# A change to a kernel

A Trainium2 kernel in raw Bass. Each change is traced through the code before it is run; then its result is given, and at the end why.

## The inputs

From the reference program:

~~~python
kernel_name = 'mk_early_fusion_d2_tok_img1024_r4_3ce176'
~~~

The reference program's inputs, by name, type and shape:

~~~text
x: float32 [8, 64, 256, 4]
txt: float32 [8, 32, 256]
L0_tok_Wq_w: float32 [64, 64]
L0_tok_Wq_b: float32 [64]
L0_tok_Wk_w: float32 [64, 64]
L0_tok_Wk_b: float32 [64]
L0_tok_Wv_w: float32 [64, 64]
L0_tok_Wv_b: float32 [64]
L0_tok_w_bias: float32 [256, 256]
L0_tok_out_w: float32 [256, 256]
L0_tok_out_b: float32 [256]
L0_tok_ln_g: float32 [256]
L0_tok_ln_b: float32 [256]
L0_tok_local_mask: bool [256, 256]
L0_attn_W_Q: float32 [512, 256]
L0_attn_W_K: float32 [512, 256]
L0_attn_W_V: float32 [512, 256]
L0_attn_W_g_w: float32 [512, 256]
L0_attn_W_g_b: float32 [512]
L0_attn_W_O: float32 [256, 512]
L0_attn_decay_log: float32 [8]
L0_ffn_weight: float32 [256, 256]
L1_attn_w_qkv: float32 [768, 256]
L1_attn_w_conv1: float32 [256]
L1_ffn_gate_w: float32 [8, 256]
L1_ffn_W1: float32 [8, 384, 256]
L1_ffn_W2: float32 [8, 256, 192]
L1_ffn_Ws1: float32 [768, 256]
L1_ffn_Ws2: float32 [256, 384]
~~~

## The kernel

This version passes the check below. Parts that the changes do not touch are left out, as marked.

~~~python
from contextlib import ExitStack
import concourse.bass as bass
from concourse import mybir
F32 = mybir.dt.float32
F32R = mybir.dt.float32r
BF16 = mybir.dt.bfloat16
U8 = mybir.dt.uint8
U32 = mybir.dt.uint32
ALU = mybir.AluOpType
ACT = mybir.ActivationFunctionType
AX = mybir.AxisListType
P = 128
B, F, L, H0 = 8, 64, 256, 4
TXT = 32
D = 256
T = L + TXT
NT = 3
TP = NT * P
ROWS = (P, P, TXT)
NQ = P // TXT
NI = B * T // P
NGR = NI // NT
HA, DK = 8, 64
QR = P // (HA // 2)
DA = HA * DK
E, HE, HS = 8, 192, 384
# ... lines 27 to 31 left out
FC = D // P
WIDTHS = (T, T - P, 2 * TXT)
SCORE_COLS = sum(WIDTHS)
def ge(eng, sem, value):
    if isinstance(value, int) and value <= 0:
        return
    eng.wait_ge(sem, value)
class Steps:
    def __init__(self, eng, sem, start):
        self.eng, self.sem, self.n = eng, sem, start
    def __call__(self, ins):
        self.n = self.n + 1
        ins.then_inc(self.sem, 1)
# ... lines 45 to 61 left out
def token_mixer(nc, g, ins):
    with ExitStack() as ctx:
        def sb(name, shape, dt=F32):
            return ctx.enter_context(nc.sbuf_tensor(name, shape, dt))
        def sem(name):
            return ctx.enter_context(nc.semaphore(name))
        ps = g["ps"]
        hres = g["hres"]
        ident, gam = g["ident"], g["gam"]
# ... lines 71 to 87 left out
        yt = sb("a_yt", [P, FC, L])
# ... lines 89 to 125 left out
        hi_done = sem("a_hi_done")
# ... lines 127 to 142 left out
        def _(sp):
# ... lines 144 to 156 left out
            sp.dma_start(draw[:], row_broadcast(ins["decay_log"], HA)).then_inc(gam_in, 16)
            for i, n in enumerate("qkv"):
                sp.dma_start(wqkv[0:F, i * F:(i + 1) * F], ins[f"w{n}_t"]).then_inc(w_in, 16)
                sp.dma_start(wqkv[F:F + 1, i * F:(i + 1) * F],
                             ins[f"b{n}"].rearrange("(a n) -> a n", a=1)).then_inc(w_in, 16)
            sp.dma_start(ewt[:], ins["w_bias_t"].rearrange("(s p) t -> p s t", p=P)).then_inc(ew_in, 16)
            sp.dma_start(mask8[:], ins["mask_t"].rearrange("(s p) t -> p s t", p=P)).then_inc(ew_in, 16)
            sp.dma_start(outb[:], row_broadcast(ins["out_b"], D)).then_inc(ln_in, 16)
            sp.dma_start(outw[:], ins["out_w"].rearrange("(c p) n -> p c n", p=P)).then_inc(ln_in, 16)
            sp.dma_start(lng[:], row_broadcast(ins["ln_g"], D)).then_inc(ln_in, 16)
            sp.dma_start(lnb[:], row_broadcast(ins["ln_b"], D)).then_inc(ln_in, 16)
            load_flat(0)
            load_x(1)
            for i, n in enumerate(("W_Q_t", "W_K_t", "W_V_t", "W_g_t")):
                sp.dma_start(stage[:, :, i * DA:(i + 1) * DA],
                             ins[n].rearrange("(c p) n -> p c n", p=P)).then_inc(attw_in, 16)
# ... lines 173 to 178 left out
            sp.dma_start(g["wo"][:], ins["W_O_t"].rearrange("(c p) n -> p c n", p=P)).then_inc(later_in, 16)
            for e in range(E):
                sp.dma_start(g["w1raw"][:, :, e * 2 * HE:(e + 1) * 2 * HE],
                             ins["W1_t"][e].rearrange("(c p) n -> p c n", p=P)).then_inc(later_in, 16)
                sp.dma_start(g["w2"][:, :, e, :],
                             ins["W2_t"][e].rearrange("(c p) n -> p c n", p=HE // 2)).then_inc(later_in, 16)
            sp.dma_start(g["w1raw"][:, :, E * 2 * HE:],
                         ins["Ws1_t"].rearrange("(c p) n -> p c n", p=P)).then_inc(later_in, 16)
            sp.dma_start(g["ws2"][:], ins["Ws2_t"].rearrange("(c p) n -> p c n", p=P)).then_inc(later_in, 16)
# ... lines 188 to 234 left out
            def step(b, s1, s2, s3):
                if s1:
                    qkv_products(b + 2)
                if s3:
                    turn(b)
                if s2:
                    sums(b + 1)
                if s3:
                    project(b)
            skewed(pe, step)
        @block.scalar
        def _(act):
# ... lines 247 to 265 left out
            def copy_yt(b):
                act.wait_ge(turned, b + 1)
                ge(act, out_done, b)
                nc.scalar.copy(yt[:].rearrange("p c l -> p (c l)"), ps[:, 6, :]).then_inc(yt_done, 1)
            def step(b, s1, s2, s3):
                if s3:
                    copy_yt(b)
                if s1:
                    exps(b + 2)
                if s3:
                    if isinstance(b, int) and b == 0:
                        act.wait_ge(attw_in, 16 * 4)
                    nc.scalar.copy(part_of(g["wa_hi"], b), part_of(stage, b)).then_inc(hi_done, 1)
            skewed(act, step)
        @block.vector
        def _(dve):
# ... lines 282 to 284 left out
            step(nc.vector.tensor_scalar(gam[:], gam[:], 1.0, None, ALU.add))
# ... lines 286 to 296 left out
            def divide(b):
                step = Steps(dve, y_steps, b * 2 + 2)
                dve.wait_ge(nd_done, b + 1)
                step(nc.vector.scalar_tensor_tensor(out=den[:], in0=eq[:, b % 2], scalar=1.0,
                                                    in1=ps[:, 4:6, D:2 * D], op0=ALU.add, op1=ALU.mult))
# ... lines 302 to 304 left out
            def norm(b):
# ... lines 306 to 309 left out
                nc.vector.tensor_tensor(hp[:].rearrange("p t f -> p (t f)"), ps[:, 7, :],
                                        xb[:].rearrange("p t f -> p (t f)"), ALU.add).then_inc(hp_done, 1)
                dve.wait_ge(hp_done, b + 1)
                for t in range(2):
                    last = nc.vector.bn_stats(stats[:, t, :], hp[:, t, :])
                step(last)
                nc.vector.memset(tick[:], 0.0)
                for t in range(2):
                    last = nc.vector.bn_aggr(mv[:, t, :], stats[:, t, :])
                step(last)
                nc.vector.tensor_scalar(ve[:], mv[:, :, 1:2], LN_EPS, None, ALU.add).then_inc(var_done, 1)
                dve.wait_ge(rstd_done, b + 1)
                ge(dve, gain_steps, 2 * b)
                for t in range(2):
                    last = nc.vector.tensor_scalar(hn[:, t, :], hp[:, t, :], mv[:, t, 0:1], rstd[:, t, :],
                                                   ALU.subtract, ALU.mult)
                last.then_inc(hn_done, 1)
            def step(b, s1, s2, s3):
                if s1:
                    weigh(b + 2)
                if s2:
                    divide(b + 1)
                if s3:
                    norm(b)
            skewed(dve, step)
        @block.gpsimd
        def _(pool):
# ... lines 337 to 340 left out
            for i in range(2 * B, NI):
                first = (i - 2 * B) * NQ
                pool.dma_start(hres[:, i, :], ins["txt"][first:first + NQ].rearrange("q r f -> (q r) f")
                               ).then_inc(txt_in, 16)
            def add_bias(b):
# ... lines 346 to 349 left out
                nc.gpsimd.tensor_tensor(xb[:], xfl[:], twice(outb), ALU.add).then_inc(xb_done, 1)
# ... lines 351 to 354 left out
            def gain(b):
# ... lines 356 to 358 left out
                nc.gpsimd.tensor_tensor(hres[:, bass.ds(b * 2, 2), :] if not isinstance(b, int) else
                                        hres[:, b * 2:b * 2 + 2, :], hn[:], twice(lnb),
                                        ALU.add).then_inc(gain_steps, 1)
            def split(b):
                pool.wait_ge(hi_done, b + 1)
                nc.gpsimd.tensor_tensor(part_of(g["wa_lo"], b), part_of(stage, b),
                                        part_of(g["wa_hi"], b).bitcast(F32), ALU.subtract)
            add_bias(0)
            nc.gpsimd.memset(g["decay"][:, :, SCORE_COLS - 2 * TXT:SCORE_COLS - TXT], 0.0)
            for h in range(HA):
                pool.wait_ge(decay_set, h + 1)
                nc.gpsimd.affine_select(out=g["decay"][:, h, 0:T], in_=g["decay"][:, h, 0:T],
# ... lines 371 to 373 left out
                nc.gpsimd.tensor_copy(g["decay"][:, h, T:T + P + TXT],
                                      g["decay"][:, h, 0:P + TXT]).then_inc(pool_done, 1)
                nc.gpsimd.tensor_copy(g["decay"][:, h, SCORE_COLS - TXT:SCORE_COLS],
                                      g["decay"][:, h, 0:TXT]).then_inc(pool_done, 1)
# ... lines 378 to 389 left out
def setup(nc, g):
    with ExitStack() as ctx:
# ... lines 392 to 394 left out
        def _(pool):
            nc.gpsimd.memset(g["mhalf"][:], -0.5)
            nc.gpsimd.memset(g["ident"][:], 0.0).then_inc(zeroed, 1)
            pool.wait_ge(zeroed, 1)
            nc.gpsimd.affine_select(out=g["ident"][:], in_=g["ident"][:], compare_op=ALU.not_equal,
                                    fill=1.0, base=0, pattern=[[-1, P]],
                                    channel_multiplier=1).then_inc(g["ident_ready"], 1)
def norm_stats(nc, step, tiles, stats, mv, ve, tick, var_done):
    for t, tile in enumerate(tiles):
        last = nc.vector.bn_stats(stats[:, t, :], tile)
    step(last)
    nc.vector.memset(tick[:], 0.0)
    for t in range(len(tiles)):
        last = nc.vector.bn_aggr(mv[:, t, :], stats[:, t, :])
    step(last)
    nc.vector.tensor_scalar(ve[:, 0:len(tiles)], mv[:, 0:len(tiles), 1:2], LN_EPS, None, ALU.add).then_inc(var_done, 1)
def text_rows(b):
    return slice(TXT * (b % NQ), TXT * (b % NQ) + TXT)
def text_tile(b):
    return 2 * B + b // NQ
def split_products(nc, out, x_hi, x_lo, w_hi, w_lo, start, stop):
    nc.tensor.matmul(out, x_hi, w_hi, start=start, stop=False)
    nc.tensor.matmul(out, x_hi, w_lo, start=False, stop=False)
    return nc.tensor.matmul(out, x_lo, w_hi, start=False, stop=stop)
def linear_attention(nc, g):
    with ExitStack() as ctx:
        def sb(name, shape, dt=F32):
            return ctx.enter_context(nc.sbuf_tensor(name, shape, dt))
        def sem(name):
            return ctx.enter_context(nc.semaphore(name))
        ps, hres, ident = g["ps"], g["hres"], g["ident"]
        wa_hi, wa_lo = g["wa_hi"], g["wa_lo"]
        NP = HA // 2
        NG = 3 * NP // 2
        AW = SCORE_COLS
        stats = sb("b_stats", [P, NT, 6])
        mv = sb("b_mv", [P, NT, 2])
        ve = sb("b_ve", [P, NT, 1])
        rstd = sb("b_rstd", [P, NT, 1])
        tick = sb("b_tick", [P, 1])
# ... lines 435 to 452 stand in the diff
        bg = sb("b_bg", [P, NP])
        pick = sb("b_pick", [P, P])
        spread = sb("b_spread", [P, P])
        bias_in = sem("b_bias_in")
        pick_set = sem("b_pick_set")
        tables_done = sem("b_tables_done")
# ... lines 459 to 463 left out
        hi_done = sem("b_hi_done")
# ... lines 465 to 471 left out
        v_done = sem("b_v_done")
        v_read = sem("b_v_read")
# ... lines 474 to 483 left out
        y_done = sem("b_y_done")
        y_hi_done = sem("b_y_hi_done")
        y_lo_done = sem("b_y_lo_done")
        wo_done = sem("b_wo_done")
# ... lines 488 to 493 stand in the diff
        @block.sync
        def _(sp):
            for j in range(NP):
                sp.dma_start(bg[:, j:j + 1], g["W_g_b"].rearrange("(j p a) -> j p a", p=P, a=1)[j]
                             ).then_inc(bias_in, 16)
        @block.tensor
        def _(pe):
            pe.wait_ge(pick_set, 3)
            nc.tensor.transpose(ps[:, 7, 0:P], pick[:], ident[:]).then_inc(tables_done, 1)
            def turn_x(b):
                pe.wait_ge(xn_done, b + 1)
                ge(pe, lo_done, b)
                q = text_rows(b)
# ... lines 507 to 529 stand in the diff
                        pe.wait_ge(phi_done, NP * b + (1, 2, 4)[i - 3])
                    for k in range(2):
                        cols = 2 * i + k
                        cols += 0 if i < NP else NP
                        cols = slice(cols * P, (cols + 1) * P)
                        for fc in range(FC):
                            mm = split_products(nc, ps[:, group(i) + k, 0:T], wa_hi[:, fc, cols],
                                                wa_lo[:, fc, cols], x_hi[:, fc, 0:T], x_lo[:, fc, 0:T],
                                                fc == 0, fc == FC - 1)
                    mm.then_inc(qk_done if i < NP else gate_done, 1)
            def denominators(b):
                pe.wait_ge(gate_read, 2 * (b + 1))
                pe.wait_ge(qz_done, NP * (b + 1))
                for j in range(NP):
                    rows = slice(QR * j, QR * j + QR)
                    mm = nc.tensor.matmul(ps[rows, 5, 0:T], pick[:, rows], z[:, j, :], start=True, stop=True)
                mm.then_inc(den_done, 1)
            def spread_out(b):
                for half in range(2):
                    pe.wait_ge(rd_done, 2 * b + half + 1)
                    cols = slice(half * T // 2, (half + 1) * T // 2)
                    for j in range(NP):
                        rows = slice(QR * j, QR * j + QR)
                        mm = nc.tensor.matmul(ps[:, 2 + j, cols], spread[rows, :], rd[rows, cols],
# ... lines 554 to 556 left out
            def scores(b, j):
                if j == 0:
                    pe.wait_ge(lo_done, b + 1 if b == B - 1 else b + 2)
                elif j == 1:
                    pe.wait_ge(sg_done, 2 * (b + 1))
                else:
                    pe.wait_ge(masked, NP * b + j - 1)
# ... lines 564 to 572 stand in the diff
                mm.then_inc(score_done, 1)
# ... lines 574 to 588 stand in the diff
            def attend(b):
                scores(b, 0)
                scores(b, 1)
                for j in range(NP):
                    values(b, j)
                    if j + 2 < NP:
                        scores(b, j + 2)
            def output(b, t):
# ... lines 597 to 607 stand in the diff
                    attend(b)
                if s2:
                    projections(b + 1)
                if s3:
                    output(b, 0)
                if s2:
                    if b == -1:
                        pe.wait_ge(tables_done, 2)
                    denominators(b + 1)
                if s1:
                    turn_x(b + 2)
                if s3:
# ... lines 620 to 627 stand in the diff
            act.wait_ge(tables_done, 1)
            nc.scalar.copy(spread[:], ps[:, 7, 0:P]).then_inc(tables_done, 1)
# ... lines 630 to 640 stand in the diff
                    nc.scalar.activation(ex[:, i % 2], ps[:, group(i):group(i) + 2, 0:T], ACT.Exp
                                         ).then_inc(exp_done, 1)
                for i in range(NP, NG):
                    act.wait_ge(gate_done, 2 * b + i - NP + 1)
                    if i == NP:
                        ge(act, y_done, NP * b)
                    for k in range(2):
                        j = 2 * (i - NP) + k
                        last = nc.scalar.activation(sg[:, j, :], ps[:, group(i) + k, 0:T], ACT.Sigmoid,
                                                    bias=bg[:, j:j + 1])
                    last.then_inc(gate_read, 1)
# ... lines 652 to 664 stand in the diff
                if s2:
                    evacuate(b + 1)
                if s1:
                    split_x(b + 2)
            unrolled(step, B)
        @block.vector
        def _(dve):
            step = Steps(dve, pick_set, 0)
            for r in range(2):
                rows = slice(r * DK, (r + 1) * DK)
                last = nc.vector.tensor_copy(gpair[rows, :],
                                             g["gam"][rows, :].rearrange("p (j r) -> p j r", r=2)[:, :, r])
# ... lines 677 to 682 stand in the diff
            def norm(b):
                step = Steps(dve, ln_steps, 2 * b)
                tiles = [hres[:, 2 * b + t, :] for t in range(2)]
                if b % NQ == 0:
                    tiles.append(hres[:, text_tile(b), :])
                norm_stats(nc, step, tiles, stats, mv, ve, tick, var_done)
                dve.wait_ge(rstd_done, b + 1)
                ge(dve, x_turned, b)
                for t, tile in enumerate(tiles):
                    last = nc.vector.tensor_scalar(xn[:, t, :] if t < 2 else xn_text[:], tile, mv[:, t, 0:1],
                                                   rstd[:, t, :], ALU.subtract, ALU.mult)
                last.then_inc(xn_done, 1)
# ... lines 695 to 706 stand in the diff
                    ge(dve, num_done, NP * b + j - 1)
                    nc.vector.tensor_tensor(a[:, j % 2], ps[:, bank(j):bank(j) + 2, 0:AW],
                                            g["decay"][:, 2 * j:2 * j + 2, :], ALU.mult).then_inc(masked, 1)
                    if j > 0:
                        take(b, j - 1)
                take(b, NP - 1)
            def phi(b):
                for i in range(NP):
# ... lines 715 to 719 left out
                    nc.vector.scalar_tensor_tensor(out=qk[:, 2 * i:2 * i + 2, 0:T],
                                                   in0=ps[:, group(i):group(i) + 2, 0:T], scalar=0.0,
                                                   in1=ex[:, i % 2], op0=ALU.max,
                                                   op1=ALU.add).then_inc(phi_done, 1)
                dve.wait_ge(phi_done, NP * (b + 1))
                ge(dve, den_done, b)
                for j in range(NP):
                    nc.vector.tensor_tensor_scan(z[:, j, :], gpair[:, j:j + 1].to_broadcast([P, T]),
                                                 qk[:, NP + j, 0:T], 0.0, ALU.mult, ALU.add
                                                 ).then_inc(z_done, 1)
                for j in range(NP // 2, NP):
                    dve.wait_ge(z_done, NP * b + j + 1)
                    nc.vector.tensor_tensor(z[:, j, :], z[:, j, :], qk[:, j, 0:T], ALU.mult
# ... lines 733 to 739 stand in the diff
                dve.wait_ge(den_done, b + 1)
                ge(dve, spread_done, 2 * b)
                step(nc.vector.tensor_scalar(rd[:], ps[:, 5, 0:T], ATT_EPS, None, ALU.add))
                for half in range(2):
                    cols = slice(half * T // 2, (half + 1) * T // 2)
                    nc.vector.reciprocal(rd[:, cols], rd[:, cols]).then_inc(rd_done, 1)
            def divide(b):
                dve.wait_ge(gate_read, 2 * (b + 1))
                for i in range(2):
# ... lines 749 to 761 stand in the diff
                if s1:
                    norm(b + 2)
                if s3:
                    split_y(b)
                if s2:
                    phi(b + 1)
                    invert(b + 1)
# ... lines 769 to 779 stand in the diff
            def step(b, s1, s2, s3):
                if s1:
                    pool.wait_ge(var_done, b + 3)
                    n = NT if (b + 2) % NQ == 0 else 2
                    nc.gpsimd.tensor_tensor(rstd[:, 0:n], ve[:, 0:n],
                                            g["mhalf"][:, 0:n].rearrange("p (t a) -> p t a", a=1),
                                            ALU.pow).then_inc(rstd_done, 1)
                if s2:
                    for j in range(NP // 2):
                        pool.wait_ge(z_done, NP * (b + 1) + j + 1)
                        nc.gpsimd.tensor_tensor(z[:, j, :], z[:, j, :], qk[:, j, 0:T], ALU.mult
                                                ).then_inc(qz_done, 1)
                if b == -1:
                    pool.wait_ge(tables_done, 2)
                    nc.gpsimd.tensor_copy(wo_hi[:], g["wo"][:]).then_inc(tables_done, 1)
                    pool.wait_ge(tables_done, 3)
                    nc.gpsimd.tensor_tensor(wo_lo[:], g["wo"][:], wo_hi[:].bitcast(F32), ALU.subtract
                                            ).then_inc(tables_done, 1)
            unrolled(step, B)
def feed_forward(nc, g, ins):
    with ExitStack() as ctx:
        def sb(name, shape, dt=F32):
            return ctx.enter_context(nc.sbuf_tensor(name, shape, dt))
        def sem(name):
            return ctx.enter_context(nc.semaphore(name))
        ps, hres, ident = g["ps"], g["hres"], g["ident"]
# ... lines 806 to 838 left out
        x_hi = sb("c_x_hi", [P, FC, TP], F32R)
        x_lo = sb("c_x_lo", [P, FC, TP], F32R)
# ... lines 841 to 862 left out
        hi_done = sem("c_hi_done")
# ... lines 864 to 882 left out
        def tiles(k):
# ... lines 884 to 886 left out
        def tiles_of(b):
            return [hres[:, i, :] for i in range(NT * b, NT * b + NT)]
# ... lines 889 to 893 left out
        def _(sp):
            for n, t in (("hadamard", hraw), ("ffn_w", wf), ("Wq1", wq1)):
                sp.dma_start(t[:], ins[n].rearrange("(c p) n -> p c n", p=P)).then_inc(w_in, 16)
            for c in range(FC):
                sp.dma_start(w1c[:, c:c + 1], ins["w_conv1"].rearrange("(c p a) -> c p a", p=P, a=1)[c]
                             ).then_inc(w_in, 16)
            for n, t in (("Wk1_t", g["wk_t"]), ("Wv1", g["wv"]), ("Wv1_t", g["wv_t"]), ("gate_t", g["gate"])):
                sp.dma_start(t[:], ins[n].rearrange("(c p) n -> p c n", p=P)).then_inc(later_in, 16)
            sp.wait_ge(later_in, 16 * 4)
        @block.tensor
        def _(pe):
# ... lines 905 to 918 left out
            def turn_x(b):
                pe.wait_ge(xn_done, b + 1)
                ge(pe, hi_done, b)
                ge(pe, lo_done, b)
                for fc in range(FC):
                    for t in range(NT):
                        mm = nc.tensor.transpose(ps[:, fc, t * P:(t + 1) * P],
                                                 xn[:, t, fc * P:(fc + 1) * P], ident[:])
                mm.then_inc(x_turned, 1)
            def rotate(b):
                pe.wait_ge(hi_done, b + 1)
                pe.wait_ge(lo_done, b + 1)
                ge(pe, q_done, b)
                for t in range(NT):
                    for fc in range(FC):
                        for n, x in enumerate((x_hi, x_lo)):
# ... lines 935 to 959 left out
            def step(b, s1, s2, s3, s4):
                if s2:
                    if b == -2:
                        weights()
                        pe.wait_ge(ternt_ready, 4)
                    rotate(b + 2)
                if s4:
                    agent_sums(b)
                if s2:
                    turn_q(b + 2)
                if s1:
                    turn_x(b + 3)
                if s2:
                    ternary(b + 2)
            skewed4(step, NGR)
        @block.scalar
        def _(act):
            def weights():
# ... lines 978 to 981 left out
                nc.scalar.copy(wrow[:], ps[:, 7, 0:D]).then_inc(rows_read, 1)
                nc.scalar.copy(ub[:], ps[:, 6, 0:D]).then_inc(rows_read, 1)
                act.wait_ge(prep, 1)
            def step(b, s1, s2, s3, s4):
                if b == -2:
                    weights()
                if s2:
                    act.wait_ge(inv_done, b + 3)
                    for t in range(NT):
                        last = nc.scalar.activation(qm[:, t, :], tiles(2)[:, t, :], ACT.Identity,
                                                    bias=roundc[:], scale=xinv[:, t:t + 1])
                    last.then_inc(scaled, 1)
                    act.wait_ge(q_turned, b + 3)
                    ge(act, ff_done, b + 2)
                    nc.scalar.copy(q_t[:], q_turn[:, 0:FC * TP].rearrange("p (c f) -> p c f", c=FC)
                                   ).then_inc(qt_done, 1)
                if s1:
                    act.wait_ge(x_turned, b + 4)
                    ge(act, had_done, b + 3)
                    nc.scalar.copy(x_hi[:], ps[:, 0:2, 0:TP]).then_inc(hi_done, 1)
                if s4:
                    nc.scalar.copy(part_of(g["w1_hi"], b), part_of(g["w1raw"], b)).then_inc(w_rounded, 1)
            skewed4(step, NGR)
        @block.vector
        def _(dve):
            def weights():
# ... lines 1008 to 1015 left out
                for s, f in enumerate((0.5, -0.5)):
                    last = nc.vector.tensor_scalar(wlim[:, :, s], wsc[:], f, None, ALU.mult)
                step(last)
                for c in range(FC):
                    last = nc.vector.tensor_scalar(tneg[:, c, :], wf[:, c, :], wlim[:, c, 1:2], None, ALU.is_lt)
                step(last)
                for c in range(FC):
                    last = nc.vector.scalar_tensor_tensor(out=tern[:, c, :], in0=wf[:, c, :], scalar=wlim[:, c, 0:1],
                                                          in1=tneg[:, c, :], op0=ALU.is_gt, op1=ALU.subtract)
                last.then_inc(tern_ready, 1)
                for c in range(FC):
                    nc.vector.tensor_scalar(diag[:, c, :], ident[:], wsc[:, c:c + 1], None, ALU.mult)
                    last = nc.vector.tensor_scalar(w1b[:, c, :], ones[:], w1c[:, c:c + 1], None, ALU.mult)
                    last.then_inc(pool_prep, 1)
# ... lines 1030 to 1040 left out
            def norm(b):
                dve.wait_ge(rstd_done, b + 1)
                ge(dve, x_turned, b)
                for t in range(NT):
                    last = nc.vector.tensor_scalar(xn[:, t, :], hres[:, NT * b + t, :], mv[:, t, 0:1], rstd[:, t, :],
                                                   ALU.subtract, ALU.mult)
                last.then_inc(xn_done, 1)
            def split_x(b):
                dve.wait_ge(hi_done, b + 1)
                nc.vector.tensor_tensor(x_lo[:], ps[:, 0:2, 0:TP], x_hi[:].bitcast(F32),
                                        ALU.subtract).then_inc(lo_done, 1)
# ... lines 1052 to 1057 left out
            def quantise(b):
# ... lines 1059 to 1061 left out
                nc.vector.tensor_scalar(qi[:], qm[:], ROUND, None, ALU.subtract).then_inc(q_done, 1)
            def add(b):
                dve.wait_ge(ff_done, b + 1)
                for t in range(NT):
                    r = hres[:, NT * b + t, :]
                    last = nc.vector.scalar_tensor_tensor(out=r, in0=tiles(5)[:, t, :], scalar=xsc[:, t:t + 1],
                                                          in1=r, op0=ALU.mult, op1=ALU.add)
                last.then_inc(h2_done, 1)
# ... lines 1070 to 1073 left out
            def agents(b):
                dve.wait_ge(rstd3_done, b + 1)
                for t in range(NT):
                    last = nc.vector.tensor_scalar(x3[:, NT * b + t, :], hres[:, NT * b + t, :], mv3[:, t, 0:1],
                                                   rstd3[:, t, :], ALU.subtract, ALU.mult)
                last.then_inc(x3_done, 1)
                dve.wait_ge(x3_done, b + 1)
                for t in range(NT):
                    i = NT * b + t
                    last = nc.vector.tensor_tensor_reduce(junk[:, t, :], x3[:, i, :], ub[:], 1.0, 0.0,
                                                          ALU.mult, ALU.add, agr[:, i:i + 1])
                last.then_inc(agr_done, 1)
# ... lines 1086 to 1095 left out
            def step(b, s1, s2, s3, s4):
                if b == -2:
                    weights()
                if s2:
                    scale(b + 2)
                if s1:
                    norm_sums(b + 3)
                if s2:
                    quantise(b + 2)
                if s1:
                    norm(b + 3)
                if s3:
                    agent_norm_sums(b + 1)
                if s1:
                    split_x(b + 3)
                if s3:
                    agents(b + 1)
                if s2:
                    add(b + 2)
                if s4:
                    split_w1(b)
            skewed4(step, NGR)
        @block.gpsimd
        def _(pool):
# ... lines 1120 to 1126 left out
            nc.gpsimd.affine_select(out=text, in_=text, compare_op=ALU.is_ge, fill=0.0, base=0,
                                    pattern=[[P, NI - 2 * B], [-TXT, B]], channel_multiplier=1).then_inc(mine_set, 1)
            pool.wait_ge(mine_set, 2)
            nc.gpsimd.affine_select(out=text, in_=text, compare_op=ALU.is_ge, fill=0.0, base=TXT - 1,
                                    pattern=[[-P, NI - 2 * B], [TXT, B]], channel_multiplier=-1).then_inc(mine_set, 1)
            def step(b, s1, s2, s3, s4):
                mh = g["mhalf"][:, 0:NT].rearrange("p (t a) -> p t a", a=1)
                if s1:
                    pool.wait_ge(var_done, b + 4)
                    nc.gpsimd.tensor_tensor(rstd[:], ve[:], mh, ALU.pow).then_inc(rstd_done, 1)
                if s3:
                    pool.wait_ge(var3_done, b + 2)
                    nc.gpsimd.tensor_tensor(rstd3[:], ve3[:], mh, ALU.pow).then_inc(rstd3_done, 1)
            skewed4(step, NGR)
def agent_attention(nc, g):
    with ExitStack() as ctx:
        def sb(name, shape, dt=F32):
            return ctx.enter_context(nc.sbuf_tensor(name, shape, dt))
        def sem(name):
            return ctx.enter_context(nc.semaphore(name))
        ps, hres, ident, x3 = g["ps"], g["hres"], g["ident"], g["x3"]
# ... lines 1148 to 1182 left out
        def _(pool):
# ... lines 1184 to 1189 left out
            nc.gpsimd.affine_select(out=blocks, in_=blocks, compare_op=ALU.not_equal, fill=1.0, base=0,
                                    pattern=[[-1, B], [0, TXT]], channel_multiplier=1).then_inc(sel_ready, 1)
        def spread_of(i):
            bank, half = (i // 4, (i // 2) % 2) if i < 2 * B else (6, i - 2 * B)
# ... lines 1194 to 1265 left out
        def _(dve):
            for q in range(NQ):
                rows = slice(q * TXT, q * TXT + TXT)
                last = nc.vector.tensor_copy(fold[rows, :], ident[rows, rows])
            last.then_inc(text_done, 1)
# ... lines 1271 to 1282 left out
            for i in range(NI):
# ... lines 1284 to 1286 left out
                nc.vector.tensor_tensor_reduce(junk[:, i % 4, :], x3[:, i, :], spread_of(i), 1.0, 0.0,
                                               ALU.mult, ALU.add, score[:, i:i + 1]).then_inc(scored, 1)
# ... lines 1289 to 1292 left out
            nc.vector.tensor_tensor(zero[:], agr[:], agr[:], ALU.subtract).then_inc(scored, 1)
# ... lines 1294 to 1324 left out
        def sb(name, shape, dt=F32):
            return ctx.enter_context(nc.sbuf_tensor(name, shape, dt))
# ... lines 1327 to 1364 left out
def shared_expert(nc, g):
    with ExitStack() as ctx:
        def sb(name, shape, dt=F32):
            return ctx.enter_context(nc.sbuf_tensor(name, shape, dt))
        def sem(name):
            return ctx.enter_context(nc.semaphore(name))
        ps, hres, ident = g["ps"], g["hres"], g["ident"]
# ... lines 1372 to 1379 left out
        x_hi = sb("d_x_hi", [P, FC, TP], F32R)
        x_lo = sb("d_x_lo", [P, FC, TP], F32R)
# ... lines 1382 to 1392 left out
        hi_done = sem("d_hi_done")
# ... lines 1394 to 1403 left out
        def _(sp):
            def store(b):
                sp.wait_ge(xn_done, b + 1)
                rows = g["x_rows"][b * TP:(b + 1) * TP]
                sp.dma_start(rows.rearrange("(t p) f -> p t f", p=P), xn[:]).then_inc(stored, 16)
# ... lines 1409 to 1412 left out
        def _(pe):
# ... lines 1414 to 1422 left out
            def hidden(b, i):
# ... lines 1424 to 1430 left out
                for gate in range(2):
                    col = E * 2 * HE + gate * HS + i * P
# ... lines 1433 to 1443 left out
            def output(b):
                for t in range(NT):
                    if t != 1:
                        ge(pe, z_read, 2 * b - 1 + t // 2)
                    if t == 2:
                        pe.wait_ge(sct_done, b + 1)
                    for i in range(NC):
                        if t == 0:
                            pe.wait_ge(ht_done, NC * b + i + 1)
                        mm = nc.tensor.matmul(ps[:, 6 + t // 2, (t % 2) * D:(t % 2) * D + D],
                                              ht[:, i, t * P:t * P + P], ws2[:, i, :],
                                              start=i == 0, stop=i == NC - 1)
                    if t == 1:
                        mm.then_inc(z_done, 1)
                for t in range(NT):
                    mm = nc.tensor.transpose(ps[:, 7, D + t * E:D + (t + 1) * E], sct[:, t * P:(t + 1) * P],
                                             ident[0:E, 0:E])
                mm.then_inc(z_done, 1)
            def step(b, s1, s2, s3):
                if s3:
                    for i in range(NC):
                        hidden(b, i)
                    scores(b)
                if s2:
                    turn_x(b + 1)
                if s3:
                    output(b)
            unrolled(step, NGR)
        @block.scalar
        def _(act):
            def step(b, s1, s2, s3):
                if s3:
                    for i in range(NC):
                        act.wait_ge(h_done, (NC + 1) * b + i + 1)
                        nc.scalar.activation(si[:, i, :], ps[:, 3 + 2 * (i % 2), 0:TP],
                                             ACT.Silu).then_inc(silu_done, 1)
                if s3:
                    act.wait_ge(h_done, (NC + 1) * (b + 1))
                    nc.scalar.copy(sct[:, 0:TP], ps[0:E, 5, 0:TP]).then_inc(sct_done, 1)
                if s2:
                    act.wait_ge(x_turned, b + 2)
                    nc.scalar.copy(x_hi[:], ps[:, 0:2, 0:TP]).then_inc(hi_done, 1)
            unrolled(step, NGR)
        @block.vector
        def _(dve):
            nc.vector.tensor_copy(g_hi[:], g["gate"][:]).then_inc(g_steps, 1)
            dve.wait_ge(g_steps, 1)
            nc.vector.tensor_tensor(g_lo[:], g["gate"][:], g_hi[:].bitcast(F32), ALU.subtract).then_inc(g_steps, 1)
# ... lines 1492 to 1494 left out
            def norm(b):
# ... lines 1496 to 1498 left out
                for t in range(NT):
                    last = nc.vector.tensor_scalar(xn[:, t, :], hres[:, NT * b + t, :], mv[:, t, 0:1], rstd[:, t, :],
                                                   ALU.subtract, ALU.mult)
                last.then_inc(xn_done, 1)
            def split_x(b):
                dve.wait_ge(hi_done, b + 1)
                nc.vector.tensor_tensor(x_lo[:], ps[:, 0:2, 0:TP], x_hi[:].bitcast(F32),
                                        ALU.subtract).then_inc(lo_done, 1)
# ... lines 1507 to 1511 left out
            def take(b, tiles):
                dve.wait_ge(z_done, 2 * b + 1 + tiles[0] // 2)
                for t in tiles:
                    r = hres[:, NT * b + t, :]
                    add = nc.vector.tensor_tensor(r, ps[:, 6 + t // 2, (t % 2) * D:(t % 2) * D + D],
                                                  r, ALU.add)
                if t == 1:
                    add.then_inc(z_read, 1)
# ... lines 1520 to 1523 left out
            def step(b, s1, s2, s3):
                if s3:
                    gated(b)
                if s2:
                    split_x(b + 1)
                if s1:
                    norm_sums(b + 2)
                if s3:
                    take(b, (0, 1))
                if s1:
                    norm(b + 2)
                if s3:
                    take(b, (2,))
# ... lines 1537 to 1539 left out
            def step(b, s1, s2, s3):
                if s1:
                    pool.wait_ge(var_done, b + 3)
                    nc.gpsimd.tensor_tensor(rstd[:], ve[:], g["mhalf"][:, 0:NT].rearrange("p (t a) -> p t a", a=1),
                                            ALU.pow).then_inc(rstd_done, 1)
            unrolled(step, NGR)
def route(nc, g):
    with ExitStack() as ctx:
        def sb(name, shape, dt=F32):
            return ctx.enter_context(nc.sbuf_tensor(name, shape, dt))
        def sem(name):
            return ctx.enter_context(nc.semaphore(name))
        ps = g["ps"]
# ... lines 1553 to 1592 left out
        PART = 2 * NI // 6
# ... lines 1594 to 1622 left out
        def _(pe):
# ... lines 1624 to 1635 left out
            nc.tensor.transpose(ps[:, 3, 0:2 * NB], found_t[:], g["ident"][0:2 * NB, 0:2 * NB]).then_inc(pe_done, 1)
        @block.vector
        def _(dve):
# ... lines 1639 to 1650 left out
            V.tensor_tensor(both[:], pick[0][:], pick[1][:], ALU.add).then_inc(both_done, 1)
# ... lines 1652 to 1677 left out
            rows = cols[:].rearrange("p (a j) -> p a j", a=1).to_broadcast([P, PART, P])
# ... lines 1679 to 1703 left out
def expert_blocks(nc, g):
    with ExitStack() as ctx:
        def sb(name, shape, dt=F32):
            return ctx.enter_context(nc.sbuf_tensor(name, shape, dt))
        def sem(name):
            return ctx.enter_context(nc.semaphore(name))
        ps, ident = g["ps"], g["ident"]
# ... lines 1711 to 1714 left out
        x_hi = sb("f_x_hi", [P, 2, D], F32R)
        x_lo = sb("f_x_lo", [P, 2, D], F32R)
# ... lines 1717 to 1722 left out
        hi_done = sem("f_hi_done")
# ... lines 1724 to 1733 left out
        def _(pe):
# ... lines 1735 to 1744 left out
            def hidden(j, e):
# ... lines 1746 to 1748 left out
                for fc in range(FC):
                    cols = bass.ds(e * (2 * HE), 2 * HE)
                    rows = slice(fc * P, (fc + 1) * P)
# ... lines 1752 to 1852 left out
def combine(nc, g, out):
    with ExitStack() as ctx:
        hres = g["hres"]
# ... lines 1856 to 1893 left out
def experts(nc, g, out):
    with ExitStack() as ctx:
        def sb(name, shape, dt=F32):
            return ctx.enter_context(nc.sbuf_tensor(name, shape, dt))
# ... lines 1898 to 1902 left out
        g["x_rows"] = nc.dram_tensor("x_rows", (P * NI, D), F32, kind="Internal").ap()
# ... lines 1904 to 1910 left out
        def sb(name, shape, dt=F32):
            return ctx.enter_context(nc.sbuf_tensor(name, shape, dt))
        g = {
            "ps": ctx.enter_context(nc.psum_tensor("ps", [P, 8, 512], F32)),
            "hres": sb("hres", [P, NI, D]),
            "ident": sb("ident", [P, P]),
# ... lines 1917 to 1935 left out
def kernel(**inputs):
# ... lines 1937 to 1966 left out
    ins = {n[3:]: nc.dram_tensor(n, a.shape, mybir.dt.from_np(a.dtype), kind="ExternalInput").ap()
# ... lines 1968 to 1976 left out
~~~

## The check

Each version is built for the chip and then run in the instruction-level simulator with its race detector on. The run must end, and the outputs must be finite and agree with the reference within bounds. A version can fail by a data race, a semaphore race, a deadlock, NaN or inf, wrong values, a read of memory that it has not written, or a refusal by the build. The simulator fills memory that was never written with NaN and refuses most reads of bytes that still belong to an earlier tile. The race detector takes semaphore waits and drains, with what follows from them, as order. Queue order serves between TensorE's matmuls and transposes, except in the row-tile case below; on another engine it does not order a compute instruction's write after an earlier compute instruction's read, whatever the distance. It also counts as data races, when nothing orders them, two engines on one PSUM bank and 32-partition quadrant, reads included; two matmuls from different row tiles of one tiling mode into one bank and quadrant; and two Pool instructions in which different Q7 cores both read or both write the same 16 partitions, the cores being counted from each operand's start partition. A wait on an engine's compute instruction covers its earlier compute instructions. Most reads of SBUF or PSUM bytes last written under another tensor's name are refused, padding included.

## Change 1, to the kernel above

~~~diff
--- before.py
+++ after.py
@@ -435,18 +435,21 @@
         warm = sb("b_warm", [P, 1])
         xn = sb("b_xn", [P, 2, D])
         xn_text = sb("b_xn_text", [P, D])
-        x_hi = sb("b_x_hi", [P, FC, T], F32R)
-        x_lo = sb("b_x_lo", [P, FC, T], F32R)
+        x_hi = sb("b_x_hi", [P, FC, T + P], F32R)
+        x_lo = sb("b_x_lo", [P, FC, T + P], F32R)
         qk = sb("b_qk", [P, 2 * NP, T])
         ex = sb("b_ex", [P, 2, 2, T])
-        v = sb("b_v", [P, NT, DA])
+        v = sb("b_v", [P, 2, DA])
+        v_text = sb("b_v_text", [P, DA])
         sg = sb("b_sg", [P, NP, T])
         z = sb("b_z", [P, NP, T])
         a = sb("b_a", [P, 2, 2, AW])
         rd = sb("b_rd", [P, T])
         yt = sb("b_yt", [P, NP, T])
-        y_hi = sb("b_y_hi", [P, NP, T], F32R)
-        y_lo = sb("b_y_lo", [P, NP, T], F32R)
+        y_hi = sb("b_y_hi", [P, NP, L], F32R)
+        y_lo = sb("b_y_lo", [P, NP, L], F32R)
+        y_hi_text = sb("b_y_hi_text", [P, NP, P], F32R)
+        y_lo_text = sb("b_y_lo_text", [P, NP, P], F32R)
         wo_hi = sb("b_wo_hi", [P, NP, D], F32R)
         wo_lo = sb("b_wo_lo", [P, NP, D], F32R)
         gpair = sb("b_gpair", [P, NP])
@@ -488,6 +491,18 @@
         res_done = sem("b_res_done")
         def group(i):
             return (2, 4, 6, 2, 4, 2)[i]
+        def starts(b):
+            return b % NQ == 0
+        def ends(b):
+            return b % NQ == NQ - 1
+        def v_count(b):
+            return b + (b + NQ - 1) // NQ
+        def wo_count(b):
+            return 2 * b + b // NQ
+        def res_count(b):
+            return b + b // NQ
+        def width(b):
+            return T + P if starts(b) else T
         def bank(j):
             return 4 * (j % 2)
         block = ctx.enter_context(nc.Block())
@@ -507,23 +522,27 @@
                 for fc in range(FC):
                     for t in range(2):
                         nc.tensor.transpose(ps[:, fc, t * P:(t + 1) * P], xn[:, t, fc * P:(fc + 1) * P], ident[:])
+                    if starts(b):
+                        nc.tensor.transpose(ps[:, fc, T:T + P], xn_text[:, fc * P:(fc + 1) * P], ident[:])
                     mm = nc.tensor.transpose(ps[:, fc, L:T], xn_text[q, fc * P:(fc + 1) * P], ident[q, q])
                 mm.then_inc(x_turned, 1)
             def projections(b):
                 pe.wait_ge(lo_done, b + 1)
                 ge(pe, sg_done, 2 * b)
                 ge(pe, masked, NP * b)
-                for t in range(NT):
+                for t in range(NT if starts(b) else 2):
                     for fc in range(FC):
-                        rows = slice(t * P, t * P + ROWS[t])
+                        rows = slice(t * P, t * P + P) if t < 2 else slice(T, T + P)
                         cols = slice(2 * DA, 3 * DA)
-                        mm = split_products(nc, ps[0:ROWS[t], 2 + t, :], x_hi[:, fc, rows], x_lo[:, fc, rows],
+                        mm = split_products(nc, ps[:, 2 + t, :], x_hi[:, fc, rows], x_lo[:, fc, rows],
                                             wa_hi[:, fc, cols], wa_lo[:, fc, cols], fc == 0, fc == FC - 1)
                     if t:
                         mm.then_inc(v_done, 1)
                 for i in range(NG):
-                    if i < 2:
-                        pe.wait_ge(v_read, 2 * b + i + 1)
+                    if i == 0:
+                        pe.wait_ge(v_read, v_count(b) + 1)
+                    elif i == 1:
+                        pe.wait_ge(v_read, v_count(b + 1))
                     elif i == 2:
                         ge(pe, y_done, NP * b)
                     else:
@@ -564,9 +583,10 @@
                 col = 0
                 for s in range(NT):
                     m, n = ROWS[s], WIDTHS[s]
+                    keys = slice(0, P) if s < 2 else text_rows(b)
                     for r in range(2):
                         rows = slice(DK * r, DK * r + DK)
-                        mm = nc.tensor.matmul(ps[0:m, bank(j) + r, col:col + n],
+                        mm = nc.tensor.matmul(ps[keys, bank(j) + r, col:col + n],
                                               qk[rows, NP + j, s * P:s * P + m],
                                               qk[rows, j, T - n:T], start=True, stop=True)
                     col += n
@@ -574,15 +594,19 @@
             def values(b, j):
                 pe.wait_ge(masked, NP * b + j + 1)
                 ge(pe, y_done, NP * b + j - 1)
-                if j < 2:
-                    ge(pe, res_done, 2 * (b - 1) + j + 1)
+                if j == 0:
+                    ge(pe, res_done, res_count(b - 1) + 1 if b else 0)
+                elif j == 1:
+                    ge(pe, res_done, res_count(b))
                 col = 0
                 for s in range(NT):
-                    n, kk = WIDTHS[s], ROWS[s]
+                    n = WIDTHS[s]
+                    keys = slice(0, P) if s < 2 else text_rows(b)
                     for r in range(2):
                         h = 2 * j + r
                         mm = nc.tensor.matmul(ps[DK * r:DK * r + DK, 6 + j % 2, T - n:T],
-                                              v[0:kk, s, h * DK:(h + 1) * DK], a[0:kk, j % 2, r, col:col + n],
+                                              v[:, s, h * DK:(h + 1) * DK] if s < 2 else
+                                              v_text[keys, h * DK:(h + 1) * DK], a[keys, j % 2, r, col:col + n],
                                               start=s == 0, stop=s == NT - 1)
                     col += n
                 mm.then_inc(num_done, 1)
@@ -597,11 +621,15 @@
                 if b == 0 and t == 0:
                     pe.wait_ge(tables_done, 4)
                 pe.wait_ge(y_lo_done, b + 1)
-                m = ROWS[t]
-                rows = slice(t * P, t * P + m)
+                rows = slice(t * P, t * P + P)
                 for j in range(NP):
-                    mm = split_products(nc, ps[0:m, 6 + t // 2, (t % 2) * D:(t % 2) * D + D], y_hi[:, j, rows],
-                                        y_lo[:, j, rows], wo_hi[:, j, :], wo_lo[:, j, :], j == 0, j == NP - 1)
+                    mm = split_products(nc, ps[:, 6, t * D:t * D + D], y_hi[:, j, rows], y_lo[:, j, rows],
+                                        wo_hi[:, j, :], wo_lo[:, j, :], j == 0, j == NP - 1)
+                mm.then_inc(wo_done, 1)
+            def output_text():
+                for j in range(NP):
+                    mm = split_products(nc, ps[:, 7, 0:D], y_hi_text[:, j, :], y_lo_text[:, j, :],
+                                        wo_hi[:, j, :], wo_lo[:, j, :], j == 0, j == NP - 1)
                 mm.then_inc(wo_done, 1)
             def step(b, s1, s2, s3):
                 if s3:
@@ -620,8 +648,8 @@
                     output(b, 1)
                 if s2:
                     spread_out(b + 1)
-                if s3:
-                    output(b, 2)
+                if s3 and ends(b):
+                    output_text()
             unrolled(step, B)
         @block.scalar
         def _(act):
@@ -630,11 +658,12 @@
             act.wait_ge(bias_in, 16 * NP)
             def evacuate(b):
                 nc.scalar.activation(warm[:], g["gam"][:, 0:1], ACT.Exp)
-                act.wait_ge(v_done, 2 * b + 1)
+                act.wait_ge(v_done, v_count(b) + 1)
                 ge(act, num_done, NP * b)
-                nc.scalar.copy(v[:, 0:2, :], ps[:, 2:4, :]).then_inc(v_read, 1)
-                act.wait_ge(v_done, 2 * b + 2)
-                nc.scalar.copy(v[0:TXT, 2, :], ps[0:TXT, 4, :]).then_inc(v_read, 1)
+                nc.scalar.copy(v[:], ps[:, 2:4, :]).then_inc(v_read, 1)
+                if starts(b):
+                    act.wait_ge(v_done, v_count(b) + 2)
+                    nc.scalar.copy(v_text[:], ps[:, 4, :]).then_inc(v_read, 1)
                 for i in range(NP):
                     act.wait_ge(qk_done, NP * b + i + 1)
                     ge(act, phi_done, NP * b + i - 1)
@@ -652,13 +681,14 @@
             def split_x(b):
                 act.wait_ge(x_turned, b + 1)
                 ge(act, gate_done, 2 * b)
-                nc.scalar.copy(x_hi[:], ps[:, 0:2, 0:T]).then_inc(hi_done, 1)
+                nc.scalar.copy(x_hi[:, :, 0:width(b)], ps[:, 0:2, 0:width(b)]).then_inc(hi_done, 1)
             def round_y(b):
                 for j in range(NP):
                     act.wait_ge(y_done, NP * b + j + 1)
                     if j == 0:
-                        ge(act, wo_done, 3 * b)
-                    nc.scalar.copy(y_hi[:, j, :], yt[:, j, :]).then_inc(y_hi_done, 1)
+                        ge(act, wo_done, wo_count(b))
+                    nc.scalar.copy(y_hi[:, j, :], yt[:, j, 0:L]).then_inc(y_hi_done, 1)
+                nc.scalar.copy(y_hi_text[:, :, text_rows(b)], yt[:, :, L:T]).then_inc(y_hi_done, 1)
             def step(b, s1, s2, s3):
                 if s3:
                     round_y(b)
@@ -677,6 +707,10 @@
             step(last)
             step(nc.vector.memset(pick[:], 0.0))
             nc.vector.memset(ps[:, 0:2, T:], 0.0)
+            for q in range(1, NQ):
+                last = nc.vector.tensor_copy(g["decay"][TXT * q:TXT * q + TXT, :, AW - TXT:AW],
+                                             g["decay"][0:TXT, :, AW - TXT:AW])
+            step(last)
             for r in range(2):
                 last = nc.vector.memset(pick[r * DK:(r + 1) * DK, r:P:QR], 1.0)
             step(last)
@@ -695,12 +729,14 @@
             def take(b, j):
                 dve.wait_ge(num_done, NP * b + j + 1)
                 if j == 0:
-                    ge(dve, y_hi_done, NP * b)
+                    ge(dve, y_hi_done, (NP + 1) * b)
                 nc.vector.tensor_tensor(yt[:, j, :], ps[:, 6 + j % 2, 0:T], sg[:, j, :], ALU.mult
                                         ).then_inc(y_done, 1)
             def split_y(b):
-                dve.wait_ge(y_hi_done, NP * (b + 1))
-                nc.vector.tensor_tensor(y_lo[:], yt[:], y_hi[:].bitcast(F32), ALU.subtract).then_inc(y_lo_done, 1)
+                dve.wait_ge(y_hi_done, (NP + 1) * (b + 1))
+                q = text_rows(b)
+                nc.vector.tensor_tensor(y_lo_text[:, :, q], yt[:, :, L:T], y_hi_text[:, :, q].bitcast(F32), ALU.subtract)
+                nc.vector.tensor_tensor(y_lo[:], yt[:, :, 0:L], y_hi[:].bitcast(F32), ALU.subtract).then_inc(y_lo_done, 1)
             def decay(b):
                 for j in range(NP):
                     dve.wait_ge(score_done, NP * b + j + 1)
@@ -733,7 +769,7 @@
                                             ).then_inc(qz_done, 1)
             def split_x(b):
                 dve.wait_ge(hi_done, b + 1)
-                nc.vector.tensor_tensor(x_lo[:], ps[:, 0:2, 0:T], x_hi[:].bitcast(F32),
+                nc.vector.tensor_tensor(x_lo[:, :, 0:width(b)], ps[:, 0:2, 0:width(b)], x_hi[:, :, 0:width(b)].bitcast(F32),
                                         ALU.subtract).then_inc(lo_done, 1)
             def invert(b):
                 step = Steps(dve, den_steps, b)
@@ -749,13 +785,16 @@
                     dve.wait_ge(spread_done, 2 * b + i + 1)
                     s = sg[:, 2 * i:2 * i + 2, :]
                     nc.vector.tensor_tensor(s, ps[:, 2 + 2 * i:4 + 2 * i, 0:T], s, ALU.mult).then_inc(sg_done, 1)
-            def residual(b, tiles):
-                dve.wait_ge(wo_done, 3 * b + 2 + tiles[0] // 2)
-                for t in tiles:
-                    m = ROWS[t]
-                    r = hres[:, 2 * b + t, :] if t < 2 else hres[text_rows(b), text_tile(b), :]
-                    ins = nc.vector.tensor_tensor(r, ps[0:m, 6 + t // 2, (t % 2) * D:(t % 2) * D + D], r, ALU.add)
+            def residual(b):
+                dve.wait_ge(wo_done, wo_count(b) + 2)
+                for t in range(2):
+                    r = hres[:, 2 * b + t, :]
+                    ins = nc.vector.tensor_tensor(r, ps[:, 6, t * D:t * D + D], r, ALU.add)
                 ins.then_inc(res_done, 1)
+            def residual_text(b):
+                dve.wait_ge(wo_done, wo_count(b + 1))
+                r = hres[:, text_tile(b), :]
+                nc.vector.tensor_tensor(r, ps[:, 7, 0:D], r, ALU.add).then_inc(res_done, 1)
             def step(b, s1, s2, s3):
                 if s3:
                     decay(b)
@@ -769,11 +808,11 @@
                 if s1:
                     split_x(b + 2)
                 if s3:
-                    residual(b, (0, 1))
+                    residual(b)
                 if s2:
                     divide(b + 1)
-                if s3:
-                    residual(b, (2,))
+                if s3 and ends(b):
+                    residual_text(b)
             unrolled(step, B)
         @block.gpsimd
         def _(pool):
~~~

### Trace

**Step 1, the hunks.**
- Buffers: `x_hi`/`x_lo` grow to T + P = 416 columns. `v` splits into `v` and `v_text`. `y_hi`/`y_lo` shrink to 256 columns and gain `_text` partners of 128.
- Helpers: `starts`, `ends`, `v_count`, `wo_count`, `res_count`, `width`.
- `turn_x`: a 128-row text transpose to banks 0 and 1, columns 288:416, when b is 0 or 4.
- `projections`: a bank 4 product only when `starts(b)`. The `v_done` and `v_read` counts change.
- `scores`/`values`: text keys move to partitions `text_rows(b)`. The `res_done` waits change.
- `output`/`output_text`: banks 6 and 7, `wo_done`. The text product comes once in four.
- `evacuate`, ACT `split_x`, `round_y`: new widths, and one more `y_hi_done` per b.
- Vector setup: three copies of `g["decay"]` plus `step(last)` on `pick_set`.
- `take`, `split_y`, DVE `split_x`, `residual`, `residual_text`: new counts and slices.

**Step 2, v counts.** `v_done` rises by 2 for b = 0 and 4, otherwise by 1. The totals before b = 0, 1, 2, 3, 4, 5, 8 are 0, 2, 3, 4, 5, 7, 10. `b + (b + 3)//4` gives 0, 2, 3, 4, 5, 7, 10. `v_read` has the same pattern. For b = 4, i = 0 waits for 6 (banks 2 and 3 copied) and i = 1 waits for 7 (bank 4 copied). For b = 5, both wait for 8. The counts agree.

**Step 3, x widths.** Can ACT overwrite the wider `x_hi` early? `ge(act, gate_done, 2 * b)` follows all projections of b − 1, the text product included. The DVE write of `x_lo` waits on `hi_done`, so it inherits this. For b = 0, columns 288:416 of banks 0 and 1 are written by the new transpose before `x_turned`. 416 fp32 columns fit a 512-column bank. `xn_text` is rewritten at b = 4 only after `x_turned` reaches 4. No gap here.

**Step 4, scores.** At b = 3 the text output sits at partitions 96:128, a legal start. The r = 0 and r = 1 products use different row halves and go to banks `bank(j)` and `bank(j) + 1`, so different row tiles do not share a bank. `decay` still reads all 128 partitions. In columns 448:512 the other quadrants hold older data: banks 0 and 1 were memset or written by earlier scores, while the writers of banks 4 and 5 lie partly in left-out lines. The values product reads only `a[keys, ...]`, which fits the quadrant just written.

**Step 5, values.** `v_text[keys]` and `a[keys]` both start at partition 32q, so the row groups match. `v_text` is overwritten at b = 4 after `ge(act, num_done, 16)`, which covers every read by b = 3. The `res_done` totals before b = 0, 1, 3, 4, 5, 7 are 0, 1, 3, 5, 6, 8, and `b + b//4` gives the same. At b = 4, j = 0 waits for 4 (bank 6 read) and j = 1 for 5 (bank 7 read by `residual_text(3)`). The `decay` table needs its text block on quadrants 1 to 3, which is what the new setup copies provide.

**Step 6, output.** `wo_done` before b = 3 is 6, and before b = 4 it is 9. `wo_count` gives 6 and 9. `residual(3)` waits for 8 and `residual_text(3)` for 9. `round_y(4)` waits for 9, so `y_hi_text` is not overwritten while `output_text` reads it. At b = 7: 15 + 2 = 17, then `wo_count(8)` = 18, against 16 + 2 increments. Is bank 6 free for `output(b, 0)` after group 2 of `projections(b + 1)`? The i = 5 trip waits for `phi_done` NP·(b+1)+4, and PE has passed that wait by then.

**Step 7, y counts.** `y_hi_done` rises by 5 per b: four copies plus the text copy. `take` uses 5b and `split_y` uses 5(b + 1). The `y_lo_done` increment sits on the later of two DVE instructions, and a wait on it covers the earlier `y_lo_text` write. After b = 3 all 128 columns of both text buffers are filled. F32R outputs with an fp32 bitcast input repeat the existing form with unit column step.

**Step 8, vector setup.** The sequence on `Steps(dve, pick_set, 0)` is now:
- `gpair` copies, `step(last)`: `pick_set` = 1.
- `step(nc.vector.memset(pick[:], 0.0))`: 2.
- `memset(ps[:, 0:2, T:], 0.0)`: no increment.
- three decay copies, `step(last)`: 3.
- two memsets `pick[r * DK:(r + 1) * DK, r:P:QR]` to 1.0, `step(last)`: 4.

Who waits on it? The tensor block opens with `pe.wait_ge(pick_set, 3)`, and the diff leaves it alone. Its next line is `nc.tensor.transpose(ps[:, 7, 0:P], pick[:], ident[:])`. Before the change, 3 was the increment on the memset of ones. Now 3 is the decay copy, and the memsets of ones follow it.

**Step 9, can something else order those two?** `__call__` may hold a wait in left-out lines, but that would be a DVE wait and would not hold PE back. PE has only the wait for 3 before its transpose. The transpose reads all of `pick`, columns 0:128, and the DVE memsets write `pick` on both partition halves. No semaphore goes from the transpose to DVE before those memsets. The read and the writes are therefore unordered on every schedule. `spread` is copied from that transpose, so it could also hold zeros or partly filled rows, making the attention output wrong, but that comes after the conflicting access.

**Step 10, other consumers.** `denominators` reads `pick` far later, after waits on `qz_done` and `gate_read`. The `qz_done` wait reaches DVE instructions issued after setup, so that read is ordered. The decay copies precede increment 3 and DVE's own later reads. They are 32-partition moves with legal starts.

**Step 11, forecast.** The renumbered counts for v, res, wo and y hold at the first, middle and last trips. The one mismatch is the extra step on `pick_set` against the unchanged wait for 3. The increments all come from one engine in order, so it is not a semaphore race, and the wait is reachable, so there is no hang. The expected first failure is a data race on `b_pick`, between the DVE memset of ones and the PE transpose. Wrong values would rank behind it.

Verdict before the run: it fails with a data race (chance of passing: 4 in 100).

### Result

The version failed with a data race.

~~~text
RaceCondition: Single-core race (core 0)
READ(b_pick) without proper synchronization with prior op WRITE(b_pick) which is DVE instruction #118, but this READ is only synchronized with DVE instructions through #117.
Prior Instruction I-2662 : DVE Memset wait:S[b_pick_set]>=3 out=[dt.float32@b_pick_set:[[128, 64], [32, 4]]] mode=Const constant=1065353216 
Current Instruction I-684 :  PE Matmult wait:S[b_pick_set]>=3 out=[dt.float32@ps_set+3584:[[4096, 128], [1, 128]]] in=[dt.float32@ident_set:[[128, 128], [1, 128]], dt.float32@b_pick_set:[[128, 128], [1, 128]]] start_tensor_calc=True stop_tensor_calc=True is_transpose=True tile_size=(128, 128) tile_position=(0, 0)  update:S[b_tables_done]++1
~~~

## Trying a fix

Steps 8 and 9 found this fault. DVE #118, I-2662, is a memset of ones into `b_pick` that itself starts only at `b_pick_set` >= 3. The PE transpose I-684 waits for the same 3. It needs the fourth increment, which covers both memsets.

~~~diff
--- before.py
+++ after.py
@@ -514,5 +514,5 @@
         @block.tensor
         def _(pe):
-            pe.wait_ge(pick_set, 3)
+            pe.wait_ge(pick_set, 4)
             nc.tensor.transpose(ps[:, 7, 0:P], pick[:], ident[:]).then_inc(tables_done, 1)
             def turn_x(b):
~~~

The fourth increment sits on the last memset of ones, and a wait on it covers the earlier one, so the transpose reads a finished `pick`. DVE reaches it without anything from PE, so no deadlock follows. The counts of v, res, wo and y, and the banks they guard, held when traced. What remains is a waiter on `pick_set` in a left-out line, or a second fault in the wider text paths that the early race hid. Chance of passing: 88 in 100.

The patched version passed the check.

The pass confirms that waiting for the fourth increment closes the race, and shows no second fault in the simulator; the patched version was not run on a chip. The patch cures the fault and gives up no part of the change. Moving the decay copies ahead of the first `step(last)`, whose increment would then cover them, would also mend it and leave the count at 3. That place was not tried.

## Why change 1 failed

Engines are ordered only through semaphores, as the Trainium skill (Trainium Architecture — The Big Picture) states. Before the change the constant in PE's opening wait named the increment on the memsets of ones, and that protected the transpose. A chip could be harmed too: the transpose may read zeros or partly written rows of `pick`, and these pass through `ps[:, 7, 0:P]` into `spread`. The numerical effect was not run.

The trace in hindsight. Steps 8 and 9 decided it, and both hold. Step 9 left open whether `__call__` of `Steps` waits; the message shows a wait on the DVE memset, and such a wait holds back DVE only. Step 4 left the writers of PSUM banks 4 and 5 open. The patched version's pass, with only the wait changed, shows no refusal there in the simulator, nor any trouble in the new v, res, wo and y counts of steps 2, 5, 6 and 7.

To carry over. When a change inserts an incrementing step into a shared setup sequence, renumber the sequence and compare every constant wait on that semaphore in the other engines' blocks, especially those the diff leaves alone.
